# A change to a kernel

A Trainium2 kernel in raw Bass. Each change is traced through the code before it is run; then its result is given, and at the end why.

## The inputs

From the reference program:

~~~python
kernel_name = 'mk_seq_postln_d2_jaxref_r4_39dff5'
~~~

The reference program's inputs, by name, type and shape:

~~~text
L0_attn_x: float32 [2, 2048, 256]
L0_attn_wq: float32 [256, 256]
L0_attn_wk: float32 [64, 256]
L0_attn_wv: float32 [64, 256]
L0_attn_wo: float32 [256, 256]
L0_ffn_router_w: float32 [256, 8]
L0_ffn_router_b: float32 [8]
L0_ffn_w_c_fc: float32 [8, 256, 1024]
L0_ffn_b_c_fc: float32 [8, 1, 1024]
L0_ffn_w_gate: float32 [8, 256, 1024]
L0_ffn_b_gate: float32 [8, 1, 1024]
L0_ffn_w_c_proj: float32 [8, 1024, 256]
L0_ffn_b_c_proj: float32 [8, 1, 256]
L1_attn_wq: float32 [256, 256]
L1_attn_w_down: float32 [256, 128]
L1_attn_wk_up: float32 [128, 256]
L1_attn_wv_up: float32 [128, 256]
L1_attn_wo: float32 [256, 256]
L1_ffn_wqkv: float32 [2, 256, 1536]
L1_ffn_q_scale: float32 [2, 64]
L1_ffn_k_scale: float32 [2, 64]
L1_ffn_wo: float32 [2, 512, 256]
L1_ffn_ln_g: float32 [2, 256]
L1_ffn_ln_b: float32 [2, 256]
L1_ffn_w1: float32 [2, 256, 1364]
L1_ffn_b1: float32 [2, 1364]
L1_ffn_w2: float32 [2, 682, 256]
L1_ffn_b2: float32 [2, 256]
~~~

## The kernel

This version passes the check below. Parts that the changes do not touch are left out, as marked.

~~~python
from contextlib import ExitStack
import numpy as np
import concourse.bass as bass
from concourse import mybir
F32 = mybir.dt.float32
F32R = mybir.dt.float32r
BF16 = mybir.dt.bfloat16
U32 = mybir.dt.uint32
ALU = mybir.AluOpType
ACT = mybir.ActivationFunctionType
AX = mybir.AxisListType.X
ds = bass.ds
P = 128
B, S, D = 2, 2048, 256
# ... lines 15 to 29 left out
class Semaphores:
    def __init__(self, nc):
        self.nc, self.taken, self.new = nc, [], []
    def __call__(self, name, first=1):
# ... lines 34 to 36 left out
    def start(self):
        for s, first in self.new:
            if first:
                self.nc.gpsimd.sem_inc(s, first)
# ... lines 41 to 48 left out
def wait_apart(eng, semaphore, value, fence):
    eng.wait_ge(semaphore, value + 1)
    eng.sem_inc(fence, 1)
def layer0_projections(nc, sem, xT, wqT, wkT, wvT, qh, ql, kh, kl, vs):
    NKD = NKV * HD
    STORES = 2 * KC + 2 + SUB
    with ExitStack() as ctx:
# ... lines 56 to 66 left out
        w_in, x_in = sem("A_w_in", 0), [sem(f"A_x_in{u}", 0) for u in range(2)]
# ... lines 68 to 75 left out
        def _(pool):
            for w, src in ((wq, wqT), (wk, wkT), (wv, wvT)):
                pool.dma_start(w[:], src.rearrange("(kc p) n -> p kc n", p=P)).then_inc(w_in, 16)
            with pool.Fori(0, TOK // CH // 2) as pair:
                for u in range(2):
                    wait_apart(pool, x_used, pair * 2 + u + 1, fence)
                    pool.dma_start(x[:, u], xT_v[:, :, ds(pair * (2 * CH) + u * CH, CH)]).then_inc(x_in[u], 16)
        @block.tensor
        def _(pe):
            pe.sem_inc(x_used, 2)
            pe.wait_ge(w_in, 48)
            with pe.Fori(0, TOK // CH // 2) as pair:
                for u in range(2):
                    n = pair * 2 + u
                    pe.wait_ge(x_in[u], pair * 16 + 16)
# ... lines 91 to 152 left out
def attention(nc, sem, tag, nk, page, qh, ql, kh, kl, vs, ident, ot, zeros):
    R = 3 * HD
# ... lines 155 to 165 left out
        whole, outer, middle = ([(SUB * qc + x, x * P, x * P) for x in xs] for xs in ((0,), (1, 3), (2,)))
# ... lines 167 to 173 left out
    NS = len(steps)
    chunk_of = [qc for qc, _ in steps]
    first = [t == 0 or chunk_of[t - 1] != chunk_of[t] for t in range(NS)]
    final = [t == NS - 1 or chunk_of[t + 1] != chunk_of[t] for t in range(NS)]
    order, close = [], {}
# ... lines 179 to 197 left out
    cut = [NE * (t + AHEAD) // NS for t in range(NS + 1)]
    ring = [None] * NE
# ... lines 200 to 205 left out
    number, count = [], {"piece": 0, "diag": 0, "turn": 0}
# ... lines 207 to 215 left out
    after = [[] for _ in range(NE)]
# ... lines 217 to 234 left out
    opening = [(0, e) for e in range(cut[0])]
    with ExitStack() as ctx:
# ... lines 237 to 247 left out
        one = sb("one", [2, CH], F32)
# ... lines 249 to 253 left out
        c_in, ready = sem(tag + "c_in", 0), sem(tag + "ready")
# ... lines 255 to 284 left out
        def _(pool):
            pool.dma_start(idf[:], ident).then_inc(c_in, 16)
# ... lines 287 to 312 left out
            for s in range(2):
                for u in range(2):
                    pool.dma_start(ks[s][64 * u + R:64 * u + R + 2].bitcast(F32).rearrange("r a (c t) -> r (a c) t", t=CH),
                                   one[:].unsqueeze(1).to_broadcast([2, NA * NC4, CH])).then_inc(c_in, 16)
# ... lines 317 to 332 left out
            def split(k, e, clears):
                for kind, c, back in after[e]:
# ... lines 335 to 344 left out
                    pool.tensor_tensor(parts[:, 1], whole, parts[:, 0].bitcast(F32), ALU.subtract).then_inc(m_all, 1)
# ... lines 346 to 396 left out
        def _(pe):
            def free(k, e):
# ... lines 399 to 406 left out
                if kind == "piece":
                    pe.wait_ge(max_done, kk * NP + number[n] + 2)
                elif kind == "diag":
                    pe.wait_ge(d_out, kk * ND + number[n] + 2)
                else:
                    pe.wait_ge(mr_done, (kk - late[n]) * NC4 + number[n] + 2)
            def event(k, e, s):
# ... lines 414 to 428 left out
                for n, (h, q, first, w) in enumerate(parts):
                    rows = slice(64 * (h % 2), 64 * (h % 2) + R)
                    last = pe.matmul(t[:, n * w:(n + 1) * w],
                                     qs[s][rows, q // SUB, h // 2, q % SUB * P:(q % SUB + 1) * P],
                                     ks[s][rows, h // 2 % NA, first:first + w], start=True, stop=True)
                last.then_inc(s_max, 1)
            def weigh(i, s, t):
# ... lines 436 to 440 left out
                if first[t]:
                    pe.wait_ge(o_done, i * NC4 + qc + 1)
                for kb, off, at in parts:
                    for h in range(GRP):
                        last = pe.matmul(po[VW * h:VW * (h + 1), off:CH], v[s][:, kb, h % nk],
                                         p[:, t % PSLOTS, h, at:at + CH - off], start=first[t], stop=final[t],
                                         skip_group_check=True)
                last.then_inc(pv_done, 1)
            def body(i, s, half):
                for t, (qc, parts) in enumerate(steps):
                    if first[t]:
# ... lines 452 to 458 left out
                    for pr in range(2):
                        pe.wait_ge(e_done[pr], i * NS + t + 1)
                        for kb, off, at in parts:
                            for h in (2 * pr, 2 * pr + 1):
                                rows = slice(64 * (h % 2), 64 * (h % 2) + R + 2)
# ... lines 464 to 470 left out
                    elif not static(i, 0):
                        weigh(i - 1, 1 - s, NS - 2 + t)
                    some(2, NE)
            pe.wait_ge(c_in, 16 * CONSTS)
            pe.wait_ge(q_in[0], 16 * LOADS)
            for k, e in opening:
# ... lines 477 to 481 left out
        def _(act):
            def evict(k, e):
# ... lines 484 to 486 left out
                if kind == "diag":
                    d = number[e]
# ... lines 489 to 491 left out
                    act.activation(dm[:, d % DSLOTS], pm[slots[e]][:].rearrange("p (n k) -> p n k", k=P), ACT.Copy
                                   ).then_inc(d_out, 1)
                else:
                    c = number[e]
                    act.wait_ge(mt_done, (k - late[e]) * NC4 + c + 2)
                    act.wait_ge(m_in, (k - late[e]) * (NC4 * 32) + c * 32 + 1)
                    act.activation(mrow[:], pm[slots[e]][0:2 * GRP * SUB, 0:P], ACT.Copy, scale=-1.0).then_inc(mr_done, 1)
            def copy_out(i, qc):
# ... lines 500 to 502 left out
                act.activation(o[:, qc % 2], po[:], ACT.Copy).then_inc(o_done, 1)
            for k, e in opening:
                evict(k, e)
            def body(i, s, half):
                for t, qc in enumerate(chunk_of):
# ... lines 508 to 514 left out
                    if t and first[t - 1]:
                        if qc:
                            copy_out(i, qc - 1)
                        elif not static(i, 0):
# ... lines 519 to 524 left out
        def _(dve):
            def event(k, e):
# ... lines 527 to 534 left out
                for kind, x, back in after[e]:
                    if not exists(k, back):
                        continue
                    if kind == "reduce":
                        qb, u = ring[x][1]
                        d = number[x]
# ... lines 541 to 555 left out
            for k, e in opening:
# ... lines 557 to 562 left out
E_, HID_E = 8, 1024
TOPK = 2
CAP = int(1.2 * TOPK * S // E_)
ROWS = B * CAP
ZW = E_ * ROWS * D // P // 32
class Chain:
    def __init__(self, eng, semaphore, per):
        self.eng, self.sem, self.per, self.n, self.base = eng, semaphore, per, 0, 0
    def start(self, i):
        self.base, self.n = i * self.per, 0
    def link(self, ins):
        self.n += 1
        ins.then_inc(self.sem, 1)
        self.eng.wait_ge(self.sem, self.base + self.n + 1)
    def end(self):
        assert self.n == self.per, self.n
def attention_output(nc, sem, tag, ot, woT, x_src, X, ident, router, xp, inverse):
    with ExitStack() as ctx:
# ... lines 581 to 596 left out
        rw = sb("rw", [P, KC, E_], F32)
        rb = sb("rb", [P, E_], F32)
        pb = [ctx.enter_context(nc.psum_tensor(f"{tag}pb{i}", [P, CH], F32)) for i in range(5)]
        w_in, a_in = sem(tag + "w_in", 0), [sem(f"{tag}a_in{u}", 0) for u in range(2)]
# ... lines 601 to 609 left out
        def chunks(eng, body):
            with eng.Fori(0, B) as b:
                with eng.Fori(0, CPB // 2) as pair:
                    for u in range(2):
                        body(b * CPB + pair * 2 + u, b, pair, u)
        def skewed(eng, first, second, swapped=False):
            def both(n, *nxt):
                if swapped:
                    second(n)
                first(n + 1, *nxt)
# ... lines 620 to 622 left out
            first(0, 0, 0, 0)
            for b in range(B):
                with eng.Fori(0, last) as pair:
# ... lines 626 to 633 left out
        def _(pool):
            pool.dma_start(wo[:], woT.rearrange("(kc p) n -> p kc n", p=P)).then_inc(w_in, 16)
            pool.dma_start(idf[:], ident).then_inc(w_in, 16)
            pool.memset(eps[:], EPS).then_inc(eps_set, 1)
            if router:
                pool.dma_start(rw[:], router[0].rearrange("(kc p) n -> p kc n", p=P)).then_inc(w_in, 16)
                pool.dma_start(rb[:], router[1]).then_inc(w_in, 16)
            if x_src is not None:
                pool.dma_start(X[:], x_src.rearrange("(t p) c -> p t c", p=P)).then_inc(w_in, 16)
# ... lines 643 to 647 left out
            chunks(pool, body)
        @block.tensor
        def _(pe):
            pe.wait_ge(w_in, wcount * 16)
# ... lines 652 to 659 left out
            def logits(n):
                if router:
# ... lines 662 to 668 left out
                    for s in range(SUB):
                        for c in range(KC):
                            last = pe.matmul(pb[4][:, s * E_:(s + 1) * E_], xnT[:, c, s * P:(s + 1) * P], rw[:, c],
# ... lines 672 to 675 left out
        def _(act):
            act.wait_ge(eps_set, 2)
            def body(n, b, pair, u):
# ... lines 679 to 681 left out
                if xp is not None:
                    for s in range(SUB):
                        act.dma_start(xp[ds(b * (S + 1) + pair * (2 * CH) + u * CH + s * P + 1, P), :], xn[:, s]
                                      ).then_inc(st_done, 16)
                act.activation(X[:, ds(n * SUB, SUB), :], xn[:], ACT.Copy).then_inc(x_copied, 1)
            def turned(n):
                if router:
                    act.wait_ge(t_done, n + 2)
                    for c in range(KC):
                        last = act.activation(xnT[:, c], pb[2 + c][:], ACT.Copy)
# ... lines 692 to 694 left out
        def _(dve):
# ... lines 696 to 698 left out
            dve.wait_ge(w_in, wcount * 16)
            def body(n, b, pair, u):
# ... lines 701 to 720 left out
                for s in range(SUB):
                    last = dve.tensor_scalar(xn[:, s], y[:, s], mv[:, s, 0:1], rs[:, s:s + 1], ALU.subtract, ALU.mult)
# ... lines 723 to 727 left out
            def keep_logits(n):
                if router:
                    dve.wait_ge(lg_done, n + 2)
                    dve.tensor_tensor(router[2][:, ds(n * SUB, SUB), :],
                                      pb[4][:, 0:SUB * E_].rearrange("p (s e) -> p s e", e=E_),
                                      rb[:].unsqueeze(1).to_broadcast([P, SUB, E_]), ALU.add).then_inc(lg_kept, 1)
# ... lines 734 to 736 left out
        def _(sp):
            def body(n, b, pair, u):
                sp.wait_ge(c_ready, n + 1)
                for m in range(KC):
                    cols = ds(pair * (2 * CH) + u * CH, CH)
                    o = ot[ds(b * (NH * VW) + m * (NH * VW // KC), NH * VW // KC), cols].rearrange(
                        "(h r) t -> h r t", r=VW)
                    sp.dma_start(num[:, u, m], o[:, 0:HD]).then_inc(a_in[u], 16)
                    sp.dma_start(den[:, u, m], inverse[ds(b * NH + m * (NH // KC), NH // KC), cols].unsqueeze(1)
# ... lines 746 to 751 left out
            chunks(sp, body)
            if xp is not None:
                sp.wait_ge(st_done, 16 * SUB * (TOK // CH) + 1)
def route(nc, sem, LG, tri, iota8, ones, slot_s, slot_g, prob):
    NK = TOPK
    QT = S // P
    SEQ = NK * QT
    with ExitStack() as ctx:
# ... lines 760 to 763 left out
        oh = sb("oh", [P, B, NK, QT, E_], F32)
        trs = sb("trs", [P, P], F32)
        on = sb("on", [P, P], F32)
        io = sb("io", [P, E_], F32)
        ca = sb("ca", [P, B, SEQ, E_], F32)
        cb = sb("cb", [P, B, SEQ, E_], F32)
        pos = sb("pos", [P, B, SEQ, E_], F32)
# ... lines 771 to 779 left out
        c_in, dch, oh_done, cum_done = sem("D_c_in", 0), sem("D_dch"), sem("D_oh"), sem("D_cum")
# ... lines 781 to 784 left out
        def _(sp):
            for dst, src in ((trs, tri), (on, ones), (io, iota8)):
                sp.dma_start(dst[:], src).then_inc(c_in, 16)
        @block.tensor
        def _(pe):
            pe.wait_ge(c_in, 48)
# ... lines 791 to 799 left out
        def _(dve):
# ... lines 801 to 805 left out
            dve.wait_ge(c_in, 48)
# ... lines 807 to 812 left out
            dve.tensor_tensor(dif[:], m8[:, :, 1], m8[:, :, 0], ALU.subtract).then_inc(dif_done, 1)
# ... lines 814 to 816 left out
            for b in range(B):
                for k in range(NK):
                    last = dve.tensor_tensor(
                        oh[:, b, k], io[:].unsqueeze(1).to_broadcast([P, QT, E_]),
                        ixf[:, k, b * QT:(b + 1) * QT].unsqueeze(2).to_broadcast([P, QT, E_]), ALU.is_equal)
            last.then_inc(oh_done, 1)
            dve.wait_ge(cum_done, 2)
            tot = pt[:].rearrange("p (b s e) -> p b s e", b=B, e=E_)
# ... lines 825 to 831 left out
            link(dve.tensor_tensor(pos[:], pc[:].rearrange("p (b s e) -> p b s e", b=B, e=E_), a[:], ALU.add))
            link(dve.tensor_tensor(c[:], pos[:], oh[:].rearrange("p b k t e -> p b (k t) e"), ALU.mult))
            link(dve.tensor_reduce(pf[:].rearrange("p b k t -> p b (k t)"), c[:], AX, ALU.add))
            for b in range(B):
                for k in range(NK):
                    last = dve.tensor_scalar(base[:, b, k], ixf[:, k, b * QT:(b + 1) * QT], float(ROWS),
                                             float(b * CAP - 1), ALU.mult, ALU.add)
            link(last)
            link(dve.tensor_scalar(of[:], pf[:], float(CAP), float(E_ * ROWS), ALU.is_gt, ALU.mult))
# ... lines 841 to 848 left out
HT = HID_E // P
XT = -(-ROWS // P)
LAST = ROWS - (XT - 1) * P
def experts(nc, sem, X, slot_s, ein, eout, wfc, bfc, wgate, bgate, wproj, bproj, ident):
    chunks = [(t, XT // 3 + (t + XT // 3 + 1 == XT)) for t in range(0, XT - 1, XT // 3)]
    NCH = len(chunks)
    WG = 4
    WC = HID_E // WG
    PARTS = ((0, 0), (0, 1), (1, 0))
    def width(t, k):
        return min(ROWS, (t + k) * P) - t * P
    with ExitStack() as ctx:
        sb = lambda n, s, t: ctx.enter_context(nc.sbuf_tensor("E_" + n, s, t))
        wfg = sb("wfg", [P, 2, KC, HID_E], F32)
        wp = sb("wp", [P, HT, D], F32)
        wfg_p = [sb(f"wfg{i}", [P, 2, KC, HID_E], F32R) for i in range(2)]
        wp_p = [sb(f"wp{i}", [P, HT, D], F32R) for i in range(2)]
        bf = sb("bf", [P, 2, HT], F32)
        bg = sb("bg", [P, 2, HT], F32)
        bp = sb("bp", [P, 2, D], F32)
        xin = sb("xin", [P, 2, XT, D], F32)
        xT = [sb(f"xT{i}", [P, KC, CH], F32R) for i in range(2)]
        hs = sb("hs", [P, 2, CH], F32)
        z = sb("z", [P, 2, CH], F32)
        sl = sb("sl", [P, 2, CH], F32)
        a = [sb(f"a{i}", [P, HT, CH], F32R) for i in range(2)]
        ob = sb("ob", [P, SUB, D], F32)
        idf = sb("idf", [P, P], F32)
        pT = [ctx.enter_context(nc.psum_tensor(f"E_pT{i}", [P, CH], F32)) for i in range(2)]
# ... lines 878 to 884 stand in the diff
        z_done, s_done, a_done, o_mm, o_done = sem("E_z"), sem("E_s"), sem("E_a"), sem("E_omm"), sem("E_od")
        o_out, fence = sem("E_out"), sem("E_fence")
        sem.start()
        block = ctx.enter_context(nc.Block())
        W_LOADS, X_LOADS = 6, 2
        @block.gpsimd
        def _(pool):
            def load_weights(e, s):
                for dst, src, kc in ((wfg[:, 0], wfc, KC), (wfg[:, 1], wgate, KC), (wp[:], wproj, HT)):
                    pool.dma_start(dst, src[ds(e * kc * P, kc * P), :].rearrange("(k p) n -> p k n", p=P)
                                   ).then_inc(w_in[s], 16)
                pool.dma_start(bf[:, s], bfc[ds(e * P, P), :]).then_inc(w_in[s], 16)
                pool.dma_start(bg[:, s], bgate[ds(e * P, P), :]).then_inc(w_in[s], 16)
                pool.dma_start(bp[:, s], bproj[ds(e, 1), :].to_broadcast([P, D])).then_inc(w_in[s], 16)
            def load_rows(e, s):
                rows = e * ROWS
                pool.dma_start(xin[:, s, 0:XT - 1], ein[ds(rows, (XT - 1) * P), :].rearrange("(t p) c -> p t c", p=P)
                               ).then_inc(x_in[s], 16)
                pool.dma_start(xin[0:LAST, s, XT - 1], ein[ds(rows + (XT - 1) * P, LAST), :]).then_inc(x_in[s], 16)
            load_weights(0, 0)
            for b in range(B):
                for k in range(TOPK):
# ... lines 907 to 915 stand in the diff
                load_weights(e, s)
            with pool.Fori(0, E_ // 2 - 1) as pair:
                following(pair * 2 + 1, 1)
# ... lines 919 to 933 stand in the diff
        def _(pe):
# ... lines 935 to 942 stand in the diff
                        r = min(P, ROWS - (t + j) * P)
                        last = pe.transpose(pT[h][:, j * P:j * P + r], xin[0:r, s, t + j, h * P:(h + 1) * P],
                                            idf[0:r, 0:r])
                last.then_inc(t_done, 1)
            def body(pair, s, c, nxt):
                q, (t, k) = number(pair, s, c), chunks[c]
                w = width(t, k)
                pe.wait_ge(xt_done, q + 2)
                for ht in range(HT):
                    if c == 0 and ht * P % WC == 0:
                        pe.wait_ge(wlo_done, (pair * 2 + s) * WG + ht * P // WC + 2)
                    pe.wait_ge(z_done, q * HT + ht + 2)
                    for i, bank in enumerate((pH, pG)):
                        for kc in range(KC):
                            for j, (pw, px) in enumerate(PARTS):
                                last = pe.matmul(bank[ht % 2][:, 0:w], wfg_p[pw][:, i, kc, ht * P:(ht + 1) * P],
                                                 xT[px][:, kc, 0:w], start=kc + j == 0, stop=kc == KC - 1 and j == 2)
                    last.then_inc(hg_done, 1)
                if nxt:
                    turn(*nxt)
                if c == 0:
                    pe.wait_ge(plo_done, (pair * 2 + s) * WG + WG + 1)
                pe.wait_ge(o_done, q + 1)
                for ht in range(HT):
                    pe.wait_ge(a_done, q * HT + ht + 4)
                    for j in range(k):
                        r = min(P, ROWS - (t + j) * P)
                        for i, (pa, pw) in enumerate(PARTS):
                            last = pe.matmul(pO[j // 2][0:r, j % 2 * D:(j % 2 + 1) * D],
                                             a[pa][:, ht, j * P:j * P + r], wp_p[pw][:, ht],
                                             start=j % 2 + ht + i == 0, stop=ht == HT - 1 and i == 2,
                                             skip_group_check=True)
                last.then_inc(o_mm, 1)
            every(pe, turn, body)
        @block.scalar
        def _(act):
            def rows_hi(pair, s, c):
                q, w = number(pair, s, c), width(*chunks[c])
                act.wait_ge(t_done, q + 2)
                act.wait_ge(hg_done, q * HT + 1)
                for h in range(KC):
                    last = act.activation(xT[0][:, h, 0:w], pT[h][:, 0:w], ACT.Copy)
                last.then_inc(xhi_done, 1)
            def silu(q, ht, w):
                act.wait_ge(z_done, q * HT + ht + 4)
# ... lines 988 to 1001 stand in the diff
                                   ).then_inc(hs_done, 1)
                    if ht == 0:
                        act.wait_ge(o_mm, q + 1)
                    else:
                        silu(q, ht - 1, w)
                    if c == 0 and ht < WG:
                        part = slice(ht * (HT // WG), (ht + 1) * (HT // WG))
                        act.activation(wp_p[0][:, part], wp[:, part], ACT.Copy).then_inc(phi_done, 1)
# ... lines 1010 to 1016 stand in the diff
                dve.sem_inc(s, 2)
            def rows_lo(pair, s, c):
                q, w = number(pair, s, c), width(*chunks[c])
                dve.wait_ge(xhi_done, q + 2)
                for h in range(KC):
                    last = dve.tensor_tensor(xT[1][:, h, 0:w], pT[h][:, 0:w], xT[0][:, h, 0:w].bitcast(F32),
                                             ALU.subtract)
                last.then_inc(xt_done, 1)
            def low(q, ht, w):
# ... lines 1026 to 1040 stand in the diff
                    dve.scalar_tensor_tensor(z[:, ht % 2, 0:w], pG[ht % 2][:, 0:w], bg[:, s, ht:ht + 1],
                                             hs[:, ht % 2, 0:w], ALU.add, ALU.mult).then_inc(z_done, 1)
                    if ht:
                        low(q, ht - 1, w)
                    if c == 0 and ht < WG:
                        part = slice(ht * (HT // WG), (ht + 1) * (HT // WG))
                        dve.wait_ge(phi_done, e * WG + ht + 2)
                        dve.tensor_tensor(wp_p[1][:, part], wp[:, part], wp_p[0][:, part].bitcast(F32), ALU.subtract
                                          ).then_inc(plo_done, 1)
                low(q, HT - 1, w)
                if nxt:
                    rows_lo(*nxt)
                dve.wait_ge(o_mm, q + 2)
                dve.wait_ge(o_out, e * (16 * (NCH + 1)) + 16 * c + 1)
                for j in range(k):
# ... lines 1056 to 1065 stand in the diff
                    sp.wait_ge(o_done, e * NCH + c + 2)
                    rows = e * ROWS + t * P
                    whole = k if w == k * P else k - 1
                    sp.dma_start(eout[ds(rows, whole * P), :].rearrange("(t p) c -> p t c", p=P), ob[:, 0:whole]
                                 ).then_inc(o_out, 16)
                    if whole < k:
                        sp.dma_start(eout[ds(rows + whole * P, LAST), :], ob[0:LAST, whole]).then_inc(o_out, 16)
            sp.wait_ge(o_out, 16 * (NCH + 1) * E_ + 1)
def combine_and_project(nc, sem, X, eout, slot_g, prob, cos, sin, wq, wqs, wdown, wk, wks, wv, ident,
                        qh, ql, kh, kl, vs):
    LAT = wdown.shape[1]
    QT = S // P
    RJ = 2 * KC
    STORES = 2 * RJ + SUB
    with ExitStack() as ctx:
        sb = lambda n, s, t: ctx.enter_context(nc.sbuf_tensor("F_" + n, s, t))
        Y = sb("Y", [P, NT, TOPK, D], F32)
        y = sb("y", [P, SUB, D], F32)
        xn = sb("xn", [P, SUB, D], F32)
        xnT = sb("xnT", [P, KC, CH], F32)
        lat = sb("lat", [LAT, CH], F32)
# ... lines 1087 to 1095 left out
        co = sb("co", [P, S], F32)
        si = sb("si", [P, S], F32)
# ... lines 1098 to 1104 left out
        c_in, got, eps_set = sem("F_c_in", 0), [sem(f"F_got{b}", 0) for b in range(B)], sem("F_eps")
# ... lines 1106 to 1112 left out
        def skewed(eng, first, body):
            first(0)
            for b in range(B):
                with eng.Fori(0, CPB - 1) as c:
# ... lines 1117 to 1119 left out
        def chunks(eng, body):
            with eng.Fori(0, B) as b:
                with eng.Fori(0, CPB) as c:
                    body(b * CPB + c, b, c)
        @block.gpsimd
        def _(pool):
            pool.memset(eps[:], EPS).then_inc(eps_set, 1)
            pool.memset(v[:], 1.0).then_inc(eps_set, 1)
            for b in range(B):
                for q in range(QT):
                    for k in range(TOPK):
                        pool.indirect_dma_start(Y[:, b * QT + q, k], None, eout,
                                                bass.IndirectOffsetOnAxis(slot_g[:, b, k, q:q + 1], 0),
                                                bounds_check=E_ * ROWS - 1, oob_is_err=False).then_inc(got[b], 16)
        @block.tensor
        def _(pe):
            pe.wait_ge(c_in, 16 * 9)
# ... lines 1137 to 1171 left out
        def _(act):
            act.wait_ge(eps_set, 3)
            def deviation(n):
# ... lines 1175 to 1177 left out
                act.activation(X[:, ds(n * SUB, SUB), :],
                               xn[:], ACT.Copy).then_inc(x_copied, 1)
            def turned(n):
                act.wait_ge(t_done, n + 2)
                act.wait_ge(r_mm, n * RJ + 1)
                for kc in range(KC):
                    last = act.activation(xnT[:, kc], pb[kc][:], ACT.Copy)
                last.then_inc(xt_done, 1)
            def first(n):
                deviation(n)
                turned(n)
            def body(n, b, c, nxt):
                act.wait_ge(l_done, n + 2)
                act.wait_ge(v_mm, n + 1)
                act.activation(lat[:], pb[2][0:LAT], ACT.Copy).then_inc(lat_done, 1)
# ... lines 1193 to 1195 left out
                for j in range(RJ):
                    act.wait_ge(r_done, n * RJ + j + 2)
                    act.activation(hi[:, j], r[:, j % 2], ACT.Copy).then_inc(hi_done, 1)
# ... lines 1199 to 1201 left out
                for s in range(SUB):
                    last = act.activation(v[:, s, :, 0:HD], pb[(7, 2)[s // 2]][:, s % 2 * D:(s % 2 + 1) * D].rearrange(
                        "p (h e) -> p h e", e=HD), ACT.Copy)
                last.then_inc(v_done, 1)
            skewed(act, first, body)
        @block.vector
        def _(dve):
            ch, cj = Chain(dve, nch, 2 * SUB + 2 + SUB - 1), Chain(dve, jch, RJ)
            dve.wait_ge(c_in, 16 * 9)
            dve.sem_inc(r_read, 2)
            def first(n):
                if isinstance(n, int) and n % CPB == 0:
                    dve.wait_ge(got[n // CPB], 16 * QT * TOPK)
                ch.start(n)
                for s in range(SUB):
                    tile = n * SUB + s
                    t0 = Y[:, ds(tile, 1), 0, :].rearrange("p o c -> p (o c)")
                    ch.link(dve.scalar_tensor_tensor(y[:, s], t0, prob[:, 0, ds(tile, 1)],
                                                     X[:, ds(tile, 1), :].rearrange("p o c -> p (o c)"),
                                                     ALU.mult, ALU.add))
                for s in range(SUB):
                    tile = n * SUB + s
                    t0 = Y[:, ds(tile, 1), 1, :].rearrange("p o c -> p (o c)")
                    ch.link(dve.scalar_tensor_tensor(y[:, s], t0, prob[:, 1, ds(tile, 1)], y[:, s],
                                                     ALU.mult, ALU.add))
                for s in range(SUB):
                    last = dve.bn_stats(st[:, s], y[:, s])
                ch.link(last)
                dve.sem_inc(fence, 1)
                for s in range(SUB):
                    last = dve.bn_aggr(mv[:, s], st[:, s])
                last.then_inc(var_done, 1)
                dve.wait_ge(sd_done, n + 2)
                ch.link(dve.reciprocal(rs[:], sd[:]))
                dve.wait_ge(x_copied, n + 1)
                dve.wait_ge(t_done, n + 1)
                for s in range(SUB):
                    last = dve.tensor_scalar(xn[:, s], y[:, s], mv[:, s, 0:1], rs[:, s:s + 1], ALU.subtract, ALU.mult)
                    if s == SUB - 1:
                        last.then_inc(n_done, 1)
                    else:
                        ch.link(last)
                ch.end()
            def body(n, b, c, nxt):
                if nxt is not None:
                    first(nxt)
                cj.start(n)
                for j in range(RJ):
# ... lines 1250 to 1257 left out
                    last = dve.tensor_tensor(lo[:, j], r[:, j % 2], hi[:, j].bitcast(F32), ALU.subtract)
# ... lines 1259 to 1261 left out
            skewed(dve, first, body)
            dve.wait_ge(x_copied, TOK // CH + 1)
        @block.sync
        def _(sp):
            sp.dma_start(idf[:], ident).then_inc(c_in, 16)
            for n, src in (("q", wq), ("qs", wqs)):
                sp.dma_start(wt[n][:], src.rearrange("(kc p) n -> p kc n", p=P)).then_inc(c_in, 16)
            sp.dma_start(wd[:], wdown.rearrange("(kc p) n -> p kc n", p=P)).then_inc(c_in, 16)
            for n, src in (("k", wk), ("ks", wks), ("v", wv)):
                sp.dma_start(wkt[n][:], src).then_inc(c_in, 16)
            sp.dma_start(co[:], cos).then_inc(c_in, 16)
            sp.dma_start(si[:], sin).then_inc(c_in, 16)
# ... lines 1274 to 1284 left out
            chunks(sp, body)
# ... lines 1286 to 1288 left out
WIN = S // P
# ... lines 1290 to 1293 left out
PADS = S + 1
PADW = S + P
PAIRS = INNER // P
def tiles(eng, body):
    with eng.Fori(0, B) as b:
        with eng.Fori(0, WIN // 2) as pair:
            for u in range(2):
                body(b * WIN + pair * 2 + u, b, pair * 2 + u, b * (WIN // 2) + pair, u)
def local_projections(nc, sem, tag, xp, wqkv, tab, scales, ident, qT, kT, ve):
# ... lines 1303 to 1306 left out
    with ExitStack() as ctx:
# ... lines 1308 to 1317 left out
        R = sb("R", [P, 2, WIN, LD], F32)
# ... lines 1319 to 1333 left out
        w_in, id_in, tab_in = [sem(f"{tag}w_in{i}", 0) for i in range(KC)], sem(tag + "id_in", 0), sem(tag + "tab_in", 0)
        h_in, v_set = [sem(f"{tag}h_in{u}", 0) for u in range(2)], sem(tag + "vs")
        t_done, hi_done, ht_done = sem(tag + "t", 2), sem(tag + "hi"), sem(tag + "ht")
        whi_done, wlo_done, qk_mm, v_mm = sem(tag + "whi"), sem(tag + "wlo"), sem(tag + "qkmm"), sem(tag + "vmm", 2)
# ... lines 1338 to 1347 left out
        def _(sp):
            sp.dma_start(w[:, 0], wqkv[0:P, :]).then_inc(w_in[0], 16)
            sp.dma_start(w[:, 1], wqkv[P:2 * P, :]).then_inc(w_in[1], 16)
# ... lines 1351 to 1371 left out
            for b in range(B):
# ... lines 1373 to 1377 left out
                with sp.Fori(1, M - 1) as m:
# ... lines 1379 to 1393 left out
        def _(pe):
# ... lines 1395 to 1425 left out
            pe.wait_ge(wlo_done, 1 + KC)
            for b in range(B):
# ... lines 1428 to 1432 left out
                with pe.Fori(1, M - 1) as m:
# ... lines 1434 to 1447 left out
        def _(act):
            for kc in range(KC):
                act.wait_ge(w_in[kc], 16)
                act.activation(whi[:, kc], w[:, kc], ACT.Copy).then_inc(whi_done, 1)
            def take(b, w_, u):
# ... lines 1453 to 1455 left out
                act.activation(hhi[:, u].rearrange("p k t -> p (k t)"), ph[:, 0:D], ACT.Copy).then_inc(hi_done, 1)
            def project(b, w_, q, u):
# ... lines 1458 to 1463 left out
                act.activation(v[:, u, :, 0:LD], pv[:].rearrange("p (h e) -> p h e", e=LD), ACT.Copy
# ... lines 1465 to 1467 left out
            def turn(b, w_, q, u):
                act.wait_ge(qt_done, w_ + b * WIN + 3)
                act.wait_ge(qk_out[u], q * 32 + 1)
                act.activation(tT[:, u].rearrange("p j g t -> p j (g t)"), pt[:], ACT.Copy).then_inc(ev_done, 1)
# ... lines 1472 to 1474 left out
            for b in range(B):
# ... lines 1476 to 1480 left out
                with act.Fori(1, M - 1) as m:
# ... lines 1482 to 1519 left out
        def _(dve):
# ... lines 1521 to 1523 left out
            for kc in range(KC):
                dve.wait_ge(whi_done, 2 + kc)
                dve.tensor_tensor(wlo[:, kc], w[:, kc], whi[:, kc].bitcast(F32), ALU.subtract).then_inc(wlo_done, 1)
# ... lines 1527 to 1581 left out
def local_attention(nc, sem, tag, qT, kT, ve, wo, masks, ident, X, xp):
# ... lines 1583 to 1585 left out
    with ExitStack() as ctx:
# ... lines 1587 to 1605 left out
        mk_in, id_in, w_in = sem(tag + "mk_in", 0), sem(tag + "id_in", 0), sem(tag + "w_in", 0)
# ... lines 1607 to 1632 left out
        def _(pool):
            pool.dma_start(mk[:], masks.rearrange("(w p) k -> p w k", p=P)).then_inc(mk_in, 16)
            pool.dma_start(idf[:], ident).then_inc(id_in, 16)
            pool.dma_start(w[:], wo.rearrange("(g p) n -> p g n", p=P)).then_inc(w_in, 16)
# ... lines 1637 to 1672 left out
        def _(pe):
# ... lines 1674 to 1719 left out
            def first():
                scores(0, 0, 0)
                pe.wait_ge(id_in, 16)
                pe.wait_ge(w_in, 16)
            skewed(pe, first, body, lambda n, m, u: project(n))
        @block.scalar
        def _(act):
# ... lines 1727 to 1732 left out
            def evict(r, done):
                act.wait_ge(t_done, done)
                act.activation(pT[:, r].rearrange("p i s t -> p (i s t)"), pP[0][:], ACT.Copy).then_inc(te_done[0], 1)
            def result(n, u):
                act.wait_ge(x_done, n + 1)
                act.activation(X[:, ds(n - 1, 1), :], xn[:, 1 - u:2 - u], ACT.Copy).then_inc(xc, 1)
            def first():
                exps(0, 0, 0)
                exps(0, 0, 1)
# ... lines 1742 to 1752 left out
        def _(dve):
# ... lines 1754 to 1776 left out
            def first():
                dve.wait_ge(mk_in, 16)
                maxima(0, 0)
                for j in range(2):
                    invert(0, 0, j)
# ... lines 1782 to 1796 left out
def gated_unit(nc, sem, tag, xp, lng, lnb, w1, b1a, b1g, w2, b2, ident, X, xp_out, xp_first, out):
    NCK = TOK // CH
    final = out is not None
    with ExitStack() as ctx:
# ... lines 1801 to 1835 left out
        c_in, id_in = sem(tag + "c_in", 0), sem(tag + "id_in", 0)
# ... lines 1837 to 1863 left out
        def _(pool):
# ... lines 1865 to 1878 left out
            for dst, src in ((g_[:], lng), (b_[:], lnb), (ba[:], b1a), (bg[:], b1g), (bb[:], b2)):
                pool.dma_start(dst, src).then_inc(c_in, 16)
# ... lines 1881 to 1950 left out
        def _(act):
# ... lines 1952 to 1965 left out
            def high(n, j):
                r = rows(j)
                act.wait_ge(hid_done, n * FT + j + 4)
                act.activation(hid[0][0:r, j], hidf[0:r, j % 2], ACT.Copy).then_inc(hi_done, 1)
# ... lines 1970 to 1975 left out
            def result(n, u):
                act.wait_ge(y_done, n + 2)
                act.activation(X[:, ds(n * SUB, SUB), :], y2[:, u], ACT.Copy).then_inc(xc, 1)
# ... lines 1979 to 2000 left out
            act.activation(W1p[0][:, 0], W1[:, 0], ACT.Copy).then_inc(w1_hi, 1)
# ... lines 2002 to 2004 left out
            act.activation(W1p[0][:, 1], W1[:, 1], ACT.Copy).then_inc(w1_hi, 1)
            act.wait_ge(c_in, 16 * 5)
# ... lines 2007 to 2018 left out
        def _(dve):
# ... lines 2020 to 2038 left out
            def turned_low(n):
                dve.wait_ge(ht_hi, n + 2)
                dve.tensor_tensor(hT[1][:], hTf[:], hT[0][:].bitcast(F32), ALU.subtract).then_inc(xt_done, 1)
# ... lines 2042 to 2098 left out
            def w1_low(kc):
                dve.wait_ge(w1_hi, 2 + kc)
                dve.tensor_tensor(W1p[1][:, kc], W1[:, kc], W1p[0][:, kc].bitcast(F32), ALU.subtract).then_inc(w1_lo, 1)
# ... lines 2102 to 2111 left out
            dve.wait_ge(c_in, 16 * 5)
# ... lines 2113 to 2131 left out
def build(nc, d, out):
    with ExitStack() as ctx:
        sem = Semaphores(nc)
        keep = lambda n, s, t=F32: ctx.enter_context(nc.sbuf_tensor(n, s, t))
        scratch = lambda n, s: nc.dram_tensor(n, s, F32).ap()
# ... lines 2137 to 2142 left out
        ein, eout = scratch("ein", (E_ * ROWS, D)), scratch("eout", (E_ * ROWS, D))
# ... lines 2144 to 2157 left out
        experts(nc, sem, X, slot_s, ein, eout, d["w_fc"], d["b_fc"], d["w_gate"], d["b_gate"], d["w_proj"], d["b_proj"],
# ... lines 2159 to 2184 left out
    before = np.where(i[None, :] < i[:, None], NEG, 0.0)
# ... lines 2186 to 2189 left out
    pair = i % HD // 2
# ... lines 2191 to 2205 left out
def laid_out(v):
# ... lines 2207 to 2211 left out
    cols = lambda w: w.reshape(-1, P).T
# ... lines 2213 to 2246 left out
~~~

## The check

Each version is built for the chip and then run in the instruction-level simulator with its race detector on. The run must end, and the outputs must be finite and agree with the reference within bounds. A version can fail by a data race, a semaphore race, a deadlock, NaN or inf, wrong values, a read of memory that it has not written, or a refusal by the build. The simulator fills memory that was never written with NaN and refuses most reads of bytes that still belong to an earlier tile.

## Change 1, to the kernel above

~~~diff
--- before.py
+++ after.py
@@ -878,7 +878,8 @@
         pH = [ctx.enter_context(nc.psum_tensor(f"E_pH{i}", [P, CH], F32)) for i in range(2)]
         pG = [ctx.enter_context(nc.psum_tensor(f"E_pG{i}", [P, CH], F32)) for i in range(2)]
         pO = [ctx.enter_context(nc.psum_tensor(f"E_pO{i}", [P, CH], F32)) for i in range(2)]
-        c_in, sent = sem("E_c_in", 0), sem("E_sent", 0)
+        c_in, sent = sem("E_c_in", 0), [sem(f"E_sent{b}", 0) for b in range(B)]
+        x_first, x_rest = sem("E_x_first", 0), sem("E_x_rest", 0)
         w_in, x_in = [sem(f"E_w_in{i}", 0) for i in range(2)], [sem(f"E_x_in{i}", 0) for i in range(2)]
         whi_done, wlo_done, phi_done, plo_done = sem("E_whi"), sem("E_wlo"), sem("E_phi"), sem("E_plo")
         t_done, xhi_done, xt_done, hg_done, hs_done = sem("E_t"), sem("E_xhi"), sem("E_xt"), sem("E_hg"), sem("E_hs")
@@ -907,9 +908,9 @@
                     for q in range(S // P):
                         pool.indirect_dma_start(ein, bass.IndirectOffsetOnAxis(slot_s[:, b, k, q:q + 1], 0),
                                                 X[:, b * (S // P) + q], None, bounds_check=E_ * ROWS - 1,
-                                                oob_is_err=False).then_inc(sent, 16)
-            pool.wait_ge(sent, 16 * B * TOPK * (S // P))
-            load_rows(0, 0)
+                                                oob_is_err=False).then_inc(sent[b], 16)
+            for b in range(B):
+                pool.wait_ge(sent[b], 16 * TOPK * (S // P))
             def following(e, s):
                 wait_apart(pool, plo_done, e * WG, fence)
                 load_rows(e, s)
@@ -919,15 +920,18 @@
                 following(pair * 2 + 2, 0)
             following(E_ - 1, 1)
         def every(eng, first, body):
-            def two(pair, last):
+            def two(pair, last=False):
                 for s in range(2):
                     for c in range(NCH):
                         nxt = (pair, s, c + 1) if c < NCH - 1 else (pair, 1, 0) if s == 0 else (pair + 1, 0, 0)
                         body(pair, s, c, None if last and s == 1 and c == NCH - 1 else nxt)
             first(0, 0, 0)
-            with eng.Fori(0, E_ // 2 - 1) as pair:
-                two(pair, False)
+            two(0)
+            with eng.Fori(1, E_ // 2 - 1) as pair:
+                two(pair)
             two(E_ // 2 - 1, True)
+        def opening(pair, s):
+            return isinstance(pair, int) and pair == 0 and s == 0
         def number(pair, s, c):
             return pair * (2 * NCH) + s * NCH + c
         @block.tensor
@@ -935,8 +939,12 @@
             pe.wait_ge(c_in, 16)
             def turn(pair, s, c):
                 t, k = chunks[c]
-                if c == 0:
-                    pe.wait_ge(x_in[s], pair * (16 * X_LOADS) + 16 * X_LOADS)
+                if opening(pair, s) and c == 0:
+                    pe.wait_ge(x_first, 16)
+                elif opening(pair, s) and c == 1:
+                    pe.wait_ge(x_rest, 16 * X_LOADS)
+                elif c == 0:
+                    pe.wait_ge(x_in[s], pair * (16 * X_LOADS) + 16 * X_LOADS * s)
                 pe.wait_ge(xt_done, number(pair, s, c) + 1)
                 for h in range(KC):
                     for j in range(k):
@@ -988,14 +996,19 @@
                 act.wait_ge(a_done, q * HT + ht + 2)
                 act.activation(a[0][:, ht, 0:w], z[:, ht % 2, 0:w], ACT.Silu)
                 act.activation(sl[:, ht % 2, 0:w], z[:, ht % 2, 0:w], ACT.Silu).then_inc(s_done, 1)
+            def weights_hi(pair, s):
+                act.wait_ge(w_in[s], pair * (16 * W_LOADS) + 16 * W_LOADS)
+                act.wait_ge(hg_done, number(pair, s, 0) * HT + 1)
+                for g in range(WG):
+                    cols = slice(g * WC, (g + 1) * WC)
+                    act.activation(wfg_p[0][:, :, :, cols], wfg[:, :, :, cols], ACT.Copy).then_inc(whi_done, 1)
+            def first(pair, s, c):
+                weights_hi(pair, s)
+                rows_hi(pair, s, c)
             def body(pair, s, c, nxt):
                 q, w = number(pair, s, c), width(*chunks[c])
-                if c == 0:
-                    act.wait_ge(w_in[s], pair * (16 * W_LOADS) + 16 * W_LOADS)
-                    act.wait_ge(hg_done, q * HT + 1)
-                    for g in range(WG):
-                        cols = slice(g * WC, (g + 1) * WC)
-                        act.activation(wfg_p[0][:, :, :, cols], wfg[:, :, :, cols], ACT.Copy).then_inc(whi_done, 1)
+                if c == 0 and not opening(pair, s):
+                    weights_hi(pair, s)
                 for ht in range(HT):
                     act.wait_ge(hg_done, q * HT + ht + 2)
                     act.activation(hs[:, ht % 2, 0:w], pH[ht % 2][:, 0:w], ACT.Identity, bias=bf[:, s, ht:ht + 1]
@@ -1010,7 +1023,7 @@
                 silu(q, HT - 1, w)
                 if nxt:
                     rows_hi(*nxt)
-            every(act, rows_hi, body)
+            every(act, first, body)
         @block.vector
         def _(dve):
             for s in (z_done, a_done, s_done):
@@ -1026,15 +1039,20 @@
                 dve.wait_ge(s_done, q * HT + ht + 4)
                 dve.tensor_tensor(a[1][:, ht, 0:w], sl[:, ht % 2, 0:w], a[0][:, ht, 0:w].bitcast(F32), ALU.subtract
                                   ).then_inc(a_done, 1)
+            def weights_lo(pair, s):
+                for g in range(WG):
+                    cols = slice(g * WC, (g + 1) * WC)
+                    dve.wait_ge(whi_done, (pair * 2 + s) * WG + g + 2)
+                    dve.tensor_tensor(wfg_p[1][:, :, :, cols], wfg[:, :, :, cols],
+                                      wfg_p[0][:, :, :, cols].bitcast(F32), ALU.subtract).then_inc(wlo_done, 1)
+            def first(pair, s, c):
+                weights_lo(pair, s)
+                rows_lo(pair, s, c)
             def body(pair, s, c, nxt):
                 q, (t, k) = number(pair, s, c), chunks[c]
                 e, w = pair * 2 + s, width(t, k)
-                if c == 0:
-                    for g in range(WG):
-                        cols = slice(g * WC, (g + 1) * WC)
-                        dve.wait_ge(whi_done, e * WG + g + 2)
-                        dve.tensor_tensor(wfg_p[1][:, :, :, cols], wfg[:, :, :, cols],
-                                          wfg_p[0][:, :, :, cols].bitcast(F32), ALU.subtract).then_inc(wlo_done, 1)
+                if c == 0 and not opening(pair, s):
+                    weights_lo(pair, s)
                 for ht in range(HT):
                     dve.wait_ge(hs_done, q * HT + ht + 2)
                     dve.wait_ge(s_done, q * HT + ht + 2)
@@ -1056,10 +1074,19 @@
                     r = min(P, ROWS - (t + j) * P)
                     last = dve.tensor_tensor(ob[0:r, j], pO[j // 2][0:r, j % 2 * D:(j % 2 + 1) * D], bp[0:r, s], ALU.add)
                 last.then_inc(o_done, 1)
-            every(dve, rows_lo, body)
+            every(dve, first, body)
         @block.sync
         def _(sp):
             sp.dma_start(idf[:], ident).then_inc(c_in, 16)
+            early = chunks[0][1]
+            for b in range(B):
+                sp.wait_ge(sent[b], 16 * TOPK * (S // P))
+                if b == 0:
+                    sp.dma_start(xin[:, 0, 0:early], ein[0:early * P, :].rearrange("(t p) c -> p t c", p=P)
+                                 ).then_inc(x_first, 16)
+            sp.dma_start(xin[:, 0, early:XT - 1], ein[early * P:(XT - 1) * P, :].rearrange("(t p) c -> p t c", p=P)
+                         ).then_inc(x_rest, 16)
+            sp.dma_start(xin[0:LAST, 0, XT - 1], ein[(XT - 1) * P:ROWS, :]).then_inc(x_rest, 16)
             with sp.Fori(0, E_) as e:
                 for c, (t, k) in enumerate(chunks):
                     w = width(t, k)
~~~

### Trace

1. The hunks in order.
 - The semaphore `sent` becomes one per batch, and `x_first` and `x_rest` are new.
 - The scatters into `ein` count on `sent[b]`. Pool waits on both and no longer calls `load_rows(0, 0)`.
 - `every` peels pair 0, runs `Fori(1, E_ // 2 - 1)`, then the last pair. `opening` is new.
 - The waits of `turn` on `x_in` change.
 - On ACT and DVE the weight splits move into `weights_hi` and `weights_lo`. For expert 0 they run in `first`, ahead of the row split.
 - SP loads expert 0's rows into `xin[:, 0]` with three DMAs.

2. Constants. CAP = int(614.4) = 614, ROWS = 1228, XT = 10, LAST = 1228 - 1152 = 76. `chunks` = (0,3), (3,3), (6,4), so NCH = 3 and `early` = 3. Each `sent[b]` receives 2 * 16 DMAs of 16, which is 512. The waits ask for 16 * 2 * 16 = 512, so they need every scatter of that batch. Pool and SP both only read the count.

3. Shapes of the SP loads. `xin[:, 0, 0:3]` is [128, 3, 256] from `ein[0:384]`. `xin[:, 0, 3:9]` is six tiles from `ein[384:1152]`, 768 rows. `xin[0:76, 0, 9]` comes from `ein[1152:1228]`, 76 rows. Together these are the bytes that the removed `load_rows(0, 0)` wrote. They are plain DMAs without cast or transpose, and the Trainium skill's DMA page assigns those to SP. A row is 1 KiB, so descriptor counts are far below the limit.

4. Can the first load read rows that batch 1 is still writing? `base` is `ix * ROWS + b * CAP - 1`, and `pos` is the count within the batch; a position above CAP has 8 * 1228 added and falls past `bounds_check`. Hence, for expert 0, batch 0 fills rows 0..613 and batch 1 fills 614..1227. Other experts start at 1228. The first load ends at row 383, so the real bytes are disjoint from batch 1's. Rows never assigned in 0..383 keep whatever earlier contents `ein` had, as before; that writer is outside the printed lines.

5. What if the detector takes a scatter's destination as all of `ein`? Then SP's read after `sent[0]` would meet batch 1's unordered writes. The printed lines do not say how indirect destinations are recorded. One hint: the 64 scatters themselves have no waits between them, and the skill says DMAs of one queue are not ordered in completion; whole-tensor records would make those overlap too. This remains a risk, not a finding. The other two loads follow both `sent` waits.

6. `x_in` counts, now that slot 0 has lost its first load. `following(2,0)`, `(4,0)`, `(6,0)` give 32, 64, 96. `turn` waits `pair * 32 + 32 * s`: pair 1, s = 0 wants 32; pair 2 wants 64; pair 3 wants 96. Slot 1 gets loads for experts 1, 3, 5, 7, giving 32..128, and pair p wants p * 32 + 32. All match exactly.

7. Expert 0 on PE. `turn(0,0,0)` waits `x_first` at 16, and tiles 0..2 are covered. `turn(0,0,1)` waits `x_rest` at 32, meaning both remaining DMAs. `turn(0,0,2)` uses tiles 6..9 and needs no further wait because PE is already past `x_rest`. One semaphore for two DMAs is sound here since only the full 32 is waited for.

8. Slot reuse. `following(2, 0)` overwrites `xin[:, 0]` after `wait_apart(pool, plo_done, 8, fence)`, that is count 9, all of expert 1's low `wp` parts. DVE writes these inside body q = 3, after waits on hidden results that PE makes after turn(0,0,2) and turn(0,1,0). The SP writes and the PE reads of slot 0 are thus ordered before Pool's load.

9. Loop peeling. Pairs run 0, then 1..2, then 3: four in all. From `two(0)` the last `nxt` is (1,0,0), where `opening` is false, so PE waits `x_in[0]` at 32. In the dynamic loop `pair` is no Python int, so `opening` is false and the normal weight split is emitted. For `two(3, True)` the value is an int but not 0. `body(0,1,0)` has s = 1 and also splits weights. Each expert is split exactly once.

10. Does the new ACT/DVE order deadlock? ACT: `weights_hi(0,0)` waits `w_in[0]` at 96 (six loads, issued by Pool before the scatters) and `hg_done` at 1, its initial value. It then raises `whi_done` to 5. `rows_hi` waits `t_done` at 2, supplied by PE's turn, which waits only `c_in`, `x_first` and `xt_done` at 1. DVE: `weights_lo` waits `whi_done` 2..5, then `rows_lo` waits `xhi_done` at 2 and raises `xt_done` to 2. PE's body then waits `xt_done` 2 and `wlo_done` 2. The chain runs forward without a cycle. DVE's three `sem_inc` calls still precede `every`.

11. Waits moved with the split: `w_in` and `hg_done` travel into `weights_hi` with the same values (`number(pair, s, 0)` equals q at c = 0), and `whi_done` keeps e * 4 + g + 2. For later experts the sequence in `body` is unchanged, so overwriting `wfg_p` is still held back by `hg_done`.

12. SP blocks on `sent` before its store loop, but the scatters do not depend on stores and the idle time is harmless; `c_in` is issued first. Three semaphores are added; how semaphores are recycled between phases stands in omitted lines. No memory is allocated.

13. Weighing. All counts, slots and orders close. The riskiest access is SP's read of `ein[0:384]` beside batch 1's scatters; the `b * CAP` term in `base` separates the rows. A conservative detector would call it a data race, the only failure in sight. The forecast is a pass.

Verdict before the run: it passes the check (chance of passing: 72 in 100).

### Result

The version passed the check. It also gave the right result on a Trainium2 chip.

## Why change 1 passed

A near version failed with a data race:

~~~text
RaceCondition: Single-core race (core 0)
READ(ein) without proper synchronization with prior op WRITE(ein) that updates E_sent1 to 16, but this READ only waited on E_sent1 >= 0 since its last clear or decrement (9 increments before that are not counted). Both are SDMA packets (numbered per (queue, engine) ring, over the whole run, in the order their producers registered them): prior is packet #163 on SWDGE queue 0 (qPoolDynamic) engine 0; current is packets on SWDGE queue 0 (qPoolDynamic) engines 0,1,2,3,4,5,6,7,8,9,10,11,12,13,14,15 (#195 on engine 0): one is a single packet on engine 0 and the other is sprayed over several engines, [cut]
[cut]
~~~

From that version to this one:

~~~diff
--- before.py
+++ after.py
@@ -880,5 +880,5 @@
         pO = [ctx.enter_context(nc.psum_tensor(f"E_pO{i}", [P, CH], F32)) for i in range(2)]
         c_in, sent = sem("E_c_in", 0), [sem(f"E_sent{b}", 0) for b in range(B)]
-        x_first = sem("E_x_first", 0)
+        x_first, x_rest = sem("E_x_first", 0), sem("E_x_rest", 0)
         w_in, x_in = [sem(f"E_w_in{i}", 0) for i in range(2)], [sem(f"E_x_in{i}", 0) for i in range(2)]
         whi_done, wlo_done, phi_done, plo_done = sem("E_whi"), sem("E_wlo"), sem("E_phi"), sem("E_plo")
@@ -910,4 +910,6 @@
                                                 X[:, b * (S // P) + q], None, bounds_check=E_ * ROWS - 1,
                                                 oob_is_err=False).then_inc(sent[b], 16)
+            for b in range(B):
+                pool.wait_ge(sent[b], 16 * TOPK * (S // P))
             def following(e, s):
                 wait_apart(pool, plo_done, e * WG, fence)
@@ -940,6 +942,8 @@
                 if opening(pair, s) and c == 0:
                     pe.wait_ge(x_first, 16)
-                elif c == 0 or opening(pair, s) and c == 1:
-                    pe.wait_ge(x_in[s], pair * (16 * X_LOADS) + 16 * X_LOADS)
+                elif opening(pair, s) and c == 1:
+                    pe.wait_ge(x_rest, 16 * X_LOADS)
+                elif c == 0:
+                    pe.wait_ge(x_in[s], pair * (16 * X_LOADS) + 16 * X_LOADS * s)
                 pe.wait_ge(xt_done, number(pair, s, c) + 1)
                 for h in range(KC):
@@ -1082,6 +1086,6 @@
                                  ).then_inc(x_first, 16)
             sp.dma_start(xin[:, 0, early:XT - 1], ein[early * P:(XT - 1) * P, :].rearrange("(t p) c -> p t c", p=P)
-                         ).then_inc(x_in[0], 16)
-            sp.dma_start(xin[0:LAST, 0, XT - 1], ein[(XT - 1) * P:ROWS, :]).then_inc(x_in[0], 16)
+                         ).then_inc(x_rest, 16)
+            sp.dma_start(xin[0:LAST, 0, XT - 1], ein[(XT - 1) * P:ROWS, :]).then_inc(x_rest, 16)
             with sp.Fori(0, E_) as e:
                 for c, (t, k) in enumerate(chunks):
~~~

The easiest place to break is Pool's reading of `ein`. The scatters of both batches write it, and `following(1, 1)` then calls `load_rows(1, 1)`, which reads rows 1228 to 2455, holding expert 1's batch 1 tokens too. Its only other gate is `wait_apart(pool, plo_done, e * WG, fence)`, a count of 5. Expert 0's first chunk supplies that count, and PE starts it on `x_first`, which SP issues after `sent[0]` alone. Nothing in that chain carries `sent[1]`.

The line that holds is Pool's own loop, `pool.wait_ge(sent[b], 16 * TOPK * (S // P))`, 512 for each batch, ahead of `following`. The near version lacks it. Its message reports a READ(ein) on `qPoolDynamic` unordered with a WRITE that updates `E_sent1`, with only `E_sent1 >= 0` waited on. The read is likely the first DMA of `load_rows(1, 1)`; the message does not name it. One queue does not order them: the Trainium skill's DMA page says only the completion semaphore does.

SP's early load may run beside batch 1's scatters because it ends at row 383, while expert 0's batch 1 rows start at 614 through `b * CAP - 1`. Its other two loads follow both waits.

The trace in hindsight. The forecast was right, but the trace only partly reached the reason. Step 2 counts Pool's wait (512 per batch) and step 1 names it. No step asks what Pool reads next, or that `plo_done` does not imply `sent[1]`. Step 13 gives SP's early load as the riskiest access; the near run shows that Pool's later load was the exposed one.

One slip changes nothing: step 2 writes int(614.4), but `//` has already floored the quotient to 614.0, and CAP is 614 either way. The counts in steps 6 to 10 recount correctly. The result settles step 5's doubt for this checker: the early read beside batch 1's scatters was not reported. Step 4's row limits rest partly on left-out lines that form the cumulative count and the slot sum, and step 12's semaphore reuse is also left out.

To carry over. When a wait is split per batch and a load moves to another queue, check that every later reader on the old queue still waits for all the batches whose rows it reads.
